# A change to a kernel

A Trainium2 kernel in raw Bass. Each change is traced through the code before it is run; then its result is given, and at the end why.

## The inputs

From the reference program:

~~~python
kernel_name = 'mk_seq_preln_d1_jaxref_r4_629980'
_drawn_inputs = setup_inputs
def setup_inputs(seed: int=0):
    np.random.seed(seed)
    _w = jnp.asarray
    def _L0_attn_setup():
        import jax, jax.numpy as jnp
        import numpy as np
        HID = 512
        HEADS = 16
        HD = HID // HEADS
        EPS = 1e-06
        def _heads(x, b, s):
            return x.reshape(b, s, HEADS, HD).transpose(0, 2, 1, 3)
        key = jax.random.key(seed)
        ks = jax.random.split(key, 9)
        s = 1.0 / np.sqrt(HID)
        return {'hidden_states': jax.random.normal(ks[0], (4, 1024, HID), jnp.float32), 'q_w': jax.random.normal(ks[1], (HID, HID), jnp.float32) * s, 'q_b': jnp.zeros((HID,), jnp.float32), 'k_w': jax.random.normal(ks[2], (HID, HID), jnp.float32) * s, 'k_b': jnp.zeros((HID,), jnp.float32), 'v_w': jax.random.normal(ks[3], (HID, HID), jnp.float32) * s, 'v_b': jnp.zeros((HID,), jnp.float32), 'o_w': jax.random.normal(ks[4], (HID, HID), jnp.float32) * s, 'o_b': jnp.zeros((HID,), jnp.float32)}
    _L0_attn_in = _L0_attn_setup()
    def _L0_ffn_setup():
        import math
        import jax, jax.numpy as jnp
        import numpy as np
        NUM_EXPERTS = 8
        TOP_K = 2
        CAP_FACTOR = 1.25
        D_MODEL = 512
        D_HIDDEN = 2048
        B, S = (4, 512)
        key = jax.random.key(seed)
        ks = jax.random.split(key, 6)
        x = jax.random.normal(ks[0], (B, S, D_MODEL), dtype=jnp.float32)
        gating_w = jax.random.normal(ks[1], (D_MODEL, NUM_EXPERTS), dtype=jnp.float32) * (1.0 / math.sqrt(D_MODEL))
        w1 = jax.random.normal(ks[2], (NUM_EXPERTS, D_MODEL, D_HIDDEN), dtype=jnp.float32) * (1.0 / math.sqrt(D_MODEL))
        b1 = jnp.zeros((NUM_EXPERTS, D_HIDDEN), dtype=jnp.float32)
        w2 = jax.random.normal(ks[3], (NUM_EXPERTS, D_HIDDEN, D_MODEL), dtype=jnp.float32) * (1.0 / math.sqrt(D_HIDDEN))
        b2 = jnp.zeros((NUM_EXPERTS, D_MODEL), dtype=jnp.float32)
        return {'x': x, 'gating_w': gating_w, 'w1': w1, 'b1': b1, 'w2': w2, 'b2': b2}
    _L0_ffn_in = _L0_ffn_setup()
    _d = {'L0_attn_hidden_states': _L0_attn_in['hidden_states'], 'L0_attn_q_w': _L0_attn_in['q_w'], 'L0_attn_q_b': _L0_attn_in['q_b'], 'L0_attn_k_w': _L0_attn_in['k_w'], 'L0_attn_k_b': _L0_attn_in['k_b'], 'L0_attn_v_w': _L0_attn_in['v_w'], 'L0_attn_v_b': _L0_attn_in['v_b'], 'L0_attn_o_w': _L0_attn_in['o_w'], 'L0_attn_o_b': _L0_attn_in['o_b'], 'L0_ffn_gating_w': _L0_ffn_in['gating_w'], 'L0_ffn_w1': _L0_ffn_in['w1'], 'L0_ffn_b1': _L0_ffn_in['b1'], 'L0_ffn_w2': _L0_ffn_in['w2'], 'L0_ffn_b2': _L0_ffn_in['b2']}
    _x0 = _d['L0_attn_hidden_states']
    _d['L0_attn_hidden_states'] = jax.random.normal(jax.random.fold_in(jax.random.key(seed), 1), (4, 1024, 512), dtype=_x0.dtype)
    del _x0
    return _d
def setup_inputs(seed=0):
    import zlib
    import numpy as np
    out = dict(_drawn_inputs(seed))
    spreads = {'L0_attn_q_b': (0.0, 0.685),
     'L0_attn_k_b': (0.0, 0.8),
     'L0_attn_v_b': (0.0, 0.1),
     'L0_attn_o_b': (0.0, 0.1),
     'L0_ffn_b1': (0.0, 0.1),
     'L0_ffn_b2': (0.0, 0.1)}
    factors = {'L0_attn_q_w': 3.376}
    for name, (base, spread) in spreads.items():
        noise = np.random.default_rng([zlib.crc32(name.encode()), seed]).standard_normal(out[name].shape)
        drawn = base * np.exp(spread * noise) if base else spread * noise
        out[name] = jnp.asarray(drawn.astype(out[name].dtype))
    for name, factor in factors.items():
        out[name] = (out[name] * factor).astype(out[name].dtype)
    return out
~~~

## The kernel

This version passes the check below. Parts that the changes do not touch are left out, as marked.

~~~python
from contextlib import ExitStack
import concourse.bass as bass
from concourse import mybir
F32 = mybir.dt.float32
F32R = mybir.dt.float32r
I32 = mybir.dt.int32
ALU = mybir.AluOpType
ACT = mybir.ActivationFunctionType
AX = mybir.AxisListType
P = 128
HEAD_DIM = 32
LN_EPS = 1e-5
# ... lines 13 to 16 left out
PAD = 1024
PAD_SLOTS = 512
def moe_block(nc, x_in, wq_t, bq, wk_t, bk, wv_t, bv, wo_t, bo, gate_w, w1, b1, w2, b2, out):
    B, S, D = x_in.shape
    E, _, HID = w1.shape
    T = B * S
    NT = S // P
    NTILES = B * NT
    KC = D // P
    G = KC
    HPG = P // HEAD_DIM
    CAP = T * TOP_K * CAPACITY_NUM // (E * CAPACITY_DEN)
    STRIDE = CAP + P
    SLOTS = E * STRIDE
    BT = 4
    TT = BT * P
    MC = HID // P
    PAIRS = MC // 2
    HB = S // 512
    R = NT * E
    TPE = 3
    XRING = 4
    RRING = 3
    QUADS = 4
# ... lines 41 to 44 left out
    normed = nc.dram_tensor("normed", [T + PAD, D], F32).ap()
    normed_t = normed[0:T, :].rearrange("(b t p) d -> b t p d", b=B, p=P)
    normed_quads = normed.rearrange("t (b r) -> (t b) r", b=QUADS)
    QUAD = P // QUADS
    x_quads = nc.dram_tensor("x_quads", [NTILES, QUADS * P * P], F32).ap()
    a_quads = nc.dram_tensor("a_quads", [NTILES, QUADS * P * P], F32).ap()
    table = nc.dram_tensor("slot_table", [SLOTS + PAD_SLOTS, 2], F32).ap()
    ctx = ExitStack()
    with ctx:
        def sb(name, shape, dt=F32, scope=ctx):
            return scope.enter_context(nc.sbuf_tensor(name, shape, dt))
        def sem(name):
            return ctx.enter_context(nc.semaphore(name))
# ... lines 58 to 62 left out
        ident = sb("ident", [P, P])
        plan_f = sb("plan_f", [P, 10, E + 1])
        half_i = sb("half_i", [P, E], I32)
        early = sb("early", [P, 1])
        plan = sb("plan", [P, E], I32)
        FOURS, EXTRA, BEFORE, PACKED, COUNT, THREES, WHOLE, FIRST, ALL, SHORT = range(10)
        rows_f = sb("rows_f", [P, 4, E, TPE])
        jgrid = sb("jgrid", [P, E, TPE])
        rows = sb("rows", [P, E + 1, TPE, 2], I32)
        grid_i = sb("grid_i", [P, 2, E, TPE], I32)
        b1_all = sb("b1_all", [P, E, MC])
        b1_cur = sb("b1_cur", [P, MC])
        b2_cur = sb("b2_cur", [P, D])
# ... lines 76 to 85 stand in the diff
        DE = D + E
        whi["k"], wlo["k"] = sa("wk_hi", [P, KC, D], F32R), sa("wk_lo", [P, KC, D], F32R)
        whi["v"], wlo["v"] = sa("wv_hi", [P, KC, DE], F32R), sa("wv_lo", [P, KC, DE], F32R)
        xt_hi = sa("xt_hi", [P, KC, S], F32R)
        xt_lo = sa("xt_lo", [P, KC, S], F32R)
        whi["q"], wlo["q"] = sa("wq_hi", [P, KC, D], F32R), sa("wq_lo", [P, KC, D], F32R)
        xn = sa("xn", [P, 2, D])
# ... lines 93 to 105 left out
        with ExitStack() as before_attention:
            stage = sb("stage", [P, 2, 2048], F32, before_attention)
# ... lines 108 to 142 left out
        tabinit_i = sa("tabinit_i", [P, SLOTS // P], I32)
        tabinit = sa("tabinit", [P, SLOTS // P, 2])
        padinit_i = sa("padinit_i", [P, PAD_SLOTS // P], I32)
        padinit = sa("padinit", [P, PAD_SLOTS // P, 2])
        tok_id = sa("tok_id", [P, T // P], I32)
        ei = sa("ei", [P, E], I32)
# ... lines 149 to 157 left out
        base = sa("base", [P, E, NT + 1])
        m = sa("m", [P, 11, NT])
        slot_i = sa("slot_i", [P, 2, 2, NT], I32)
        rec = sa("rec", [P, 2, 2, NT, 2])
        RM, RS, G1, G2, I1, I2, VA, VB, SA, SB, WS = range(11)
        n_ = sem
# ... lines 164 to 204 left out
        ids_done = n_("ids_done")
# ... lines 206 to 263 left out
        def quad_tokens(row):
            return row.rearrange("p (q i) -> p q i", i=QUAD)
        def turned_rows(k):
            return xq[:].rearrange("p h (a k i) -> p k (h a) i", a=QUADS, k=KC)[:, k]
        def chunk(row, k):
            return row.rearrange("p (i k) -> p k i", k=KC)[:, k]
# ... lines 270 to 273 left out
        def carry(eng):
            eng.sem_inc(carrier, 1)
        def tiles_of(eng, e):
            n = eng.value_load(plan[0:1, slice(e, e + 1) if isinstance(e, int) else bass.ds(e, 1)],
                               min_val=0, max_val=1024 * (TPE * E + 1) + 1023)
            return (n >> 4) & 3, (n >> 2) & 3, n & 3, n >> 10
        def threes_of(eng, e):
            n = eng.value_load(plan[0:1, bass.ds(e, 1)], min_val=0, max_val=1024 * (TPE * E + 1) + 1023)
# ... lines 282 to 284 left out
        def alloc_b():
            names = {}
            def b(name, shape, dt=F32):
                names[name] = sb(name, shape, dt, pb)
            def raw(name, shape):
                with ExitStack() as over:
                    names[name] = sb(name, shape, F32, over)
# ... lines 292 to 296 left out
            b("xg", [P, BT, D])
# ... lines 298 to 300 left out
            raw("w2_raw", [P, MC, D])
            b("w2_lo", [P, MC, D], F32R)
            b("w2_hi", [P, MC, D], F32R)
            b("ys", [P, BT, D])
            b("xq", [P, BT, D])
# ... lines 306 to 309 left out
        w1_raw, w2_raw = nb["w1_raw"], nb["w2_raw"]
        xg, et_hi, et_lo, h32, h_hi, h_lo = (nb[k] for k in ("xg", "et_hi", "et_lo", "h32", "h_hi", "h_lo"))
        ys, xq = nb["ys"], nb["xq"]
        w1_landed = [n_(f"w1_landed{j}") for j in range(PAIRS)]
        w2_landed = [n_(f"w2_landed{j}") for j in range(PAIRS)]
        w1_split_hi, w1_ready = n_("w1_split_hi"), n_("w1_ready")
        w2_split_hi, w2_ready = n_("w2_split_hi"), n_("w2_ready")
# ... lines 317 to 324 stand in the diff
        et_full, et_split_hi, et_ready = n_("et_full"), n_("et_split_hi"), n_("et_ready")
        h_full, h32_done, h_split_hi, h_ready = n_("h_full"), n_("h32_done"), n_("h_split_hi"), n_("h_ready")
        mm2_done, y_full = n_("mm2_done"), n_("y_full")
        y_set, y_done = n_("y_set"), n_("y_done")
        ctx.enter_context(pb)
        h_bank = bank[1:3]
        et_bank = bank[3:5]
        y_bank = [bank[i] for i in (0, 5, 6, 7)]
        LAG = 2
        TRIMMED = 14
        TURN_AT = {12 + h: h for h in range(BT)}
# ... lines 336 to 338 left out
        Y_AT = {10 + h: h for h in range(BT)}
# ... lines 340 to 342 left out
        def _(sp):
# ... lines 344 to 353 left out
            def send_x(v):
                sp.wait_ge(xn_done, v + 1)
                sp.dma_start(x_quads[v].rearrange("(b p r) -> p b r", b=QUADS, p=P),
                             xn[:, v % 2, :].rearrange("p (b r) -> p b r", b=QUADS)).then_inc(x_sent, 16)
# ... lines 358 to 360 left out
            def send_a(v):
                sp.wait_ge(at_done, v + 1)
                sp.dma_start(a_quads[v].rearrange("(b p r) -> p b r", b=QUADS, p=P),
                             at[:, v % 2, :].rearrange("p (b r) -> p b r", b=QUADS)).then_inc(a_sent, 16)
# ... lines 365 to 383 left out
            def store_pads():
                sp.wait_ge(dconst_done, 3)
                zeros = zrow[:].unsqueeze(1).to_broadcast([P, PAD // P, D])
                sp.dma_start(normed[T:T + PAD, :].rearrange("(r p) d -> p r d", p=P), zeros).then_inc(zrow_stored, 16)
                sp.dma_start(out[T:T + PAD, :].rearrange("(r p) d -> p r d", p=P), zeros).then_inc(zrow_stored, 16)
                sp.dma_start(table[0:SLOTS, :].rearrange("(p s) c -> p s c", p=P), tabinit[:]).then_inc(tab_stored, 16)
                sp.dma_start(table[SLOTS:SLOTS + PAD_SLOTS, :].rearrange("(p s) c -> p s c", p=P), padinit[:]) \
# ... lines 391 to 401 left out
            with nc.allow_non_contiguous_dma(reason="512 biases"):
# ... lines 403 to 406 left out
            def load_w1(e, j):
                w1v = w1[e] if isinstance(e, int) else w1[bass.ds(e, 1)].rearrange("a d h -> (a d) h")
                sp.dma_start(w1_raw[:, :, 256 * j:256 * (j + 1)],
                             w1v[:, 256 * j:256 * (j + 1)].rearrange("(p c) h -> p c h", c=KC)) \
                    .then_inc(w1_landed[j], 16)
            def load_w2(e, j):
                w2v = w2[e] if isinstance(e, int) else w2[bass.ds(e, 1)].rearrange("a h d -> (a h) d")
                sp.dma_start(w2_raw[:, 2 * j:2 * j + 2, :],
                             w2v[256 * j:256 * (j + 1), :].rearrange("(c p) d -> p c d", p=P)) \
                    .then_inc(w2_landed[j], 16)
            def load_b2(e):
                b2v = b2[e:e + 1, :] if isinstance(e, int) else b2[bass.ds(e, 1), :]
                sp.dma_start(b2_cur[:], b2v.rearrange("a d -> (a d)").partition_broadcast(P)).then_inc(b2_landed, 16)
            for t in range(1, STEPS):
# ... lines 421 to 424 left out
                if t == 4:
                    load_matrix(3, wo_t)
                    with nc.allow_non_contiguous_dma(reason="biases laid out by partition"):
# ... lines 428 to 445 left out
                if t in EARLY_LOADS:
                    load_w1(0, EARLY_LOADS[t])
                if t == EARLY_W2:
                    sp.wait_ge(num_full, NTILES - NT)
                    load_w2(0, 0)
                    load_b2(0)
            sp.wait_ge(num_full, NTILES)
            load_w2(0, 1)
            store_normed(NTILES - 2)
            store_normed(NTILES - 1)
            load_w1(0, 4)
            load_w2(0, 2)
            load_w1(0, 5)
            load_w2(0, 3)
            load_w1(0, 6)
            load_w2(0, 4)
            load_w1(0, 7)
# ... lines 463 to 483 stand in the diff
            nc.gpsimd.memset(headmask[:], 1.0).then_inc(const_set, 1)
            nc.gpsimd.memset(upper[:], 1.0).then_inc(const_set, 1)
            nc.gpsimd.memset(nhalf[:], -0.5).then_inc(const_set, 1)
            nc.gpsimd.iota(tabinit_i[:], [[1, SLOTS // P]], base=0, channel_multiplier=SLOTS // P).then_inc(ids_done, 1)
            nc.gpsimd.iota(tok_id[:], [[P, T // P]], base=0, channel_multiplier=1).then_inc(ids_done, 1)
            nc.gpsimd.iota(ei[:], [[1, E]], base=0, channel_multiplier=0).then_inc(ids_done, 1)
# ... lines 490 to 496 stand in the diff
            nc.gpsimd.affine_select(out=ident[:], in_=ident[:], compare_op=ALU.not_equal, fill=1.0, base=0,
                                    pattern=[[-1, P]], channel_multiplier=1).then_inc(const_done, 1)
            nc.gpsimd.affine_select(out=headmask[:], in_=headmask[:], compare_op=ALU.is_ge, fill=0.0, base=0,
                                    pattern=[[-HEAD_DIM, HPG], [0, HEAD_DIM]], channel_multiplier=1).then_inc(mask_cut, 1)
            nc.gpsimd.affine_select(out=upper[:], in_=upper[:], compare_op=ALU.is_ge, fill=0.0, base=-1,
                                    pattern=[[1, P]], channel_multiplier=-1).then_inc(const_done, 1)
            pool.wait_ge(mask_cut, 1)
            nc.gpsimd.affine_select(out=headmask[:], in_=headmask[:], compare_op=ALU.is_ge, fill=0.0,
                                    base=HEAD_DIM - 1, pattern=[[HEAD_DIM, HPG], [0, HEAD_DIM]],
                                    channel_multiplier=-1).then_inc(const_done, 1)
# ... lines 507 to 510 left out
                nc.gpsimd.tensor_tensor(out_, tmp_, nhalf[:], ALU.pow).then_inc(ready, 1)
                pool.wait_ge(ready, v + 1)
            def load_table(e, t):
                at_ = (slice(e, e + 1) if isinstance(e, int) else bass.ds(e, 1),
                       slice(t, t + 1) if isinstance(t, int) else bass.ds(t, 1))
                first = pool.value_load(rows[0:1, at_[0], at_[1], 0], min_val=0, max_val=SLOTS + PAD_SLOTS - 3 * P)
                last = pool.value_load(rows[0:1, at_[0], at_[1], 1], min_val=0, max_val=SLOTS + PAD_SLOTS - P)
                carry(pool)
# ... lines 519 to 535 stand in the diff
                for h in range(BT):
                    nc.gpsimd.indirect_dma_start(
                        out=xg[:, h, :], out_offset=None, in_=normed,
# ... lines 539 to 557 stand in the diff
                pool.wait_ge(tabs_copied, 1)
            def hold_table(g):
                pool.wait_ge(tabg_landed, 32 * (g + 1))
                carry(pool)
                nc.gpsimd.tensor_copy(tab_m[:], tab_g[:]).then_inc(tabm_copied, 1)
                pool.wait_ge(tabm_copied, g)
                carry(pool)
            def keep_table(g):
                for h in range(BT):
                    pool.wait_ge(added[h], 16 * g)
                carry(pool)
                nc.gpsimd.tensor_copy(tab_s[:], tab_m[:]).then_inc(tabs_copied, 1)
                pool.wait_ge(tabs_copied, g + 1)
                carry(pool)
            def add_previous(g):
                for i, h in enumerate(Y_ORDER):
                    pool.wait_ge(y_done, BT * g + i + 1)
                    carry(pool)
                    nc.gpsimd.indirect_dma_start(
                        out=out, out_offset=bass.IndirectOffsetOnAxis(ap=tab_s[:, h, 0:1].bitcast(I32), axis=0),
                        in_=ys[:, h, :], in_offset=None, compute_op=ALU.add, bounds_check=T - 1, oob_is_err=False,
                    ).then_inc(added[h], 16)
            def scatter(b, part):
                pool.wait_ge(rec_done, b + 1)
                c, first = part // 2, NT // 2 * (part % 2)
                for i in range(first, first + NT // 2):
                    nc.gpsimd.indirect_dma_start(
                        out=table, out_offset=bass.IndirectOffsetOnAxis(ap=slot_i[:, b % 2, c, i:i + 1], axis=0),
                        in_=rec[:, b % 2, c, i, :], in_offset=None, bounds_check=SLOTS - 1, oob_is_err=False,
# ... lines 587 to 591 left out
            def norm_scale_2(v, part):
                one = slice(v, v + 1)
                pool.wait_ge(mv2_done, v + 1)
                nc.gpsimd.tensor_scalar(ve2[:, one], mv2[:, v, 1:2], part, LN_EPS, ALU.mult, ALU.add).then_inc(ve2_done, 1)
# ... lines 596 to 598 left out
                nc.gpsimd.tensor_scalar(shift2[:, one], mv2[:, v, 0:1], rstd2[:, one], -1.0, ALU.mult, ALU.mult) \
                    .then_inc(shift2_done, 1)
            def mean_2(v):
                pool.wait_ge(x1_done, v + 1)
                nc.gpsimd.tensor_scalar(mv2[:, v, 0:1], sum2[:, v:v + 1], 1.0 / D, None, ALU.mult).then_inc(mean2_done, 1)
            for t in range(STEPS):
# ... lines 605 to 618 left out
                if v is not None:
                    one = slice(v, v + 1)
                    norm_scale(v, mv_done, mv[:, v, 1:2], ve[:, one], rstd[:, one], ve_done, rstd_done)
                    nc.gpsimd.tensor_tensor(std[:, one], ve[:, one], rstd[:, one], ALU.mult).then_inc(std_done, 1)
# ... lines 623 to 631 left out
                if t == EARLY_TABLE:
                    nc.gpsimd.dma_start(tab_g[:], table[0:TT, :].rearrange("(h p) c -> p h c", p=P)).then_inc(tabg_landed, 32)
                if t == EARLY_TABLE + 2:
# ... lines 635 to 637 left out
                    pool.wait_ge(tabg_landed, 32)
                if t in EARLY_GATHERS:
                    for h in EARLY_GATHERS[t]:
                        nc.gpsimd.indirect_dma_start(
                            out=xg[:, h, :], out_offset=None, in_=normed[0:EARLY_BATCHES * S, :],
                            in_offset=bass.IndirectOffsetOnAxis(ap=tab_g[:, h, 0:1].bitcast(I32), axis=0),
# ... lines 644 to 654 left out
                pool.wait_ge(x1_stored[i], 16 * (NTILES // 2))
            pool.wait_ge(zrow_stored, 32)
            pool.wait_ge(plan_ready, 1)
            load_table(0, 0)
            gather_second()
            hold_table(1)
            pool.wait_ge(gathered_rows, 32 * BT)
            pool.wait_ge(et_full, 2 * KC + 1)
            def tile(g, e, t):
                load_table(e, t)
                add_previous(g)
                gather_next(g)
                keep_table(g)
                hold_table(g + 1)
            def expert(e):
                _, _, extra, before = tiles_of(pool, e)
                with pool.Fori(0, TPE - 1) as t:
                    with pool.If(t < extra):
                        tile(before + t, e, t + 1)
                tile(before + extra, e + 1, 0)
            with pool.Fori(0, E) as e:
                expert(e)
# ... lines 677 to 683 stand in the diff
            def matrix_hi(m, half):
                act.wait_ge(st_landed[2 * (m % 2) + half], 16 * (m // 2 + 1))
                nc.scalar.activation(whi[MATRICES[m]][:, 2 * half:2 * half + 2, 0:D], matrix_half(m, half), ACT.Copy) \
                    .then_inc(st_hi, 1)
            act.sem_inc(h32_done, 2)
            def split_hi(src, dst, done):
                nc.scalar.activation(dst, src[:].rearrange("p (c t) -> p c t", c=KC), ACT.Copy).then_inc(done, 1)
# ... lines 691 to 698 left out
            def rows_hi(g, k):
# ... lines 700 to 703 left out
                else:
                    act.wait_ge(et_turned, BT * g)
# ... lines 706 to 711 left out
            def b1_load(e, before):
                src = b1_all[:, e, :] if isinstance(e, int) else b1_all[:, bass.ds(e, 1), :].rearrange("p a c -> p (a c)")
                act.wait_ge(h32_done, MC * before + 2)
                carry(act)
                nc.scalar.activation(b1_cur[:], src, ACT.Copy).then_inc(b1_copied, 1)
                act.wait_ge(b1_copied, e + 1)
                carry(act)
            def relu(g, mm):
                act.wait_ge(h_full, MC * g + mm + 1)
                act.wait_ge(h_ready, MC * g + mm + 1)
                nc.scalar.activation(h32[:, mm % 2, :], h_bank[mm % 2][:], ACT.Relu, bias=b1_cur[:, mm:mm + 1]) \
                    .then_inc(h32_done, 1)
            def tile(e, g, final, last):
                split = final and not last
                for mm in range(4, MC):
# ... lines 727 to 733 left out
                tile_end(e, g, split, last)
            def tile_end(e, g, split, last):
                if last:
                    return
                act.wait_ge(h_full, MC * (g + 1))
# ... lines 739 to 778 left out
            for t in range(STEPS):
# ... lines 780 to 830 left out
                if t == EARLY_TABLE + 1:
                    act.wait_ge(q_full, N_ATT)
                    act.wait_ge(kvd_done, 2 * B)
                    nc.scalar.activation(xg[:], zrow[:].unsqueeze(1).to_broadcast([P, BT, D]), ACT.Copy).then_inc(xg_cleared, 1)
# ... lines 835 to 884 left out
            for mm in range(2, MC):
# ... lines 886 to 891 left out
            def expert(e, last):
                _, _, extra, before = tiles_of(act, e)
                with act.Fori(0, TPE - 1) as t:
                    with act.If(t < extra):
                        tile(e, before + t, False, False)
                tile(e, before + extra, True, last)
            with act.Fori(0, E - 1) as e:
# ... lines 899 to 901 left out
        def _(dve):
            ve_ = nc.vector
            dve.sem_inc(h_ready, 2)
            dve.sem_inc(et_ready, 1)
            dve.sem_inc(et_turned, BT)
            dve.sem_inc(y_done, BT)
            ve_.memset(ones[:], 1.0).then_inc(ones_set, 1)
            ve_.memset(zrow[:], 0.0).then_inc(dconst_done, 1)
            ve_.memset(padinit[:], 0.0)
            ve_.memset(tabinit[:], 0.0).then_inc(base_zeroed, 1)
            ve_.memset(pair_v[:, 512:V0 + DE], 0.0).then_inc(half_zeroed, 1)
            ve_.memset(pair_o[:, O0:512], 0.0).then_inc(half_zeroed, 1)
            ve_.memset(vx[:, :, :, P:P + 1], 1.0)
            ve_.memset(base[:, :, NT], 0.0).then_inc(base_zeroed, 1)
# ... lines 916 to 934 stand in the diff
                dve.wait_ge(st_hi, 2 * m + half + 1)
                ve_.tensor_tensor(wlo[MATRICES[m]][:, two, 0:D], matrix_half(m, half),
                                  whi[MATRICES[m]][:, two, 0:D].bitcast(F32), ALU.subtract).then_inc(st_lo, 1)
            def split_lo(src, dst, hi, done):
                ve_.tensor_tensor(dst, src[:].rearrange("p (c t) -> p c t", c=KC), hi.bitcast(F32),
                                  ALU.subtract).then_inc(done, 1)
            def w1_lo_part(e, j):
                dve.wait_ge(w1_split_hi, PAIRS * e + j + 1)
                cols = slice(256 * j, 256 * (j + 1))
                ve_.tensor_tensor(w1_lo[:, :, cols], w1_raw[:, :, cols], w1_hi[:, :, cols].bitcast(F32),
                                  ALU.subtract).then_inc(w1_ready, 1)
            def w2_lo_part(e, j):
                dve.wait_ge(w2_split_hi, PAIRS * e + j + 1)
                two = slice(2 * j, 2 * j + 2)
# ... lines 949 to 955 stand in the diff
                dve.wait_ge(et_split_hi, KC * g + k + 1)
                if isinstance(g, int):
                    src = h_bank[k % 2] if g == 0 else et_bank[k % 2]
                    ve_.tensor_tensor(et_lo[:, k, :], src[:], et_hi[:, k, :].bitcast(F32), ALU.subtract) \
                        .then_inc(et_ready, 1)
                else:
                    ve_.tensor_tensor(quad_tokens(et_lo[:, k, :]), turned_rows(k),
                                      quad_tokens(et_hi[:, k, :]).bitcast(F32), ALU.subtract).then_inc(et_ready, 1)
            def y_weighted(g):
                dve.wait_ge(y_set, BT * (g + 1))
                for i, h in enumerate(Y_ORDER):
                    if i < 2:
                        dve.wait_ge(y_full, 2 * g + i + 1)
                    else:
                        dve.wait_ge(mm2_done, MC * (g + 1) + 4)
                    ve_.scalar_tensor_tensor(out=ys[:, h, :], in0=y_bank[h][:], scalar=tab_s[:, h, 1:2], in1=ys[:, h, :],
                                             op0=ALU.mult, op1=ALU.add).then_inc(y_done, 1)
            def hidden(g, mm):
                v = MC * g + mm
                dve.wait_ge(h32_done, v + 3)
                dve.wait_ge(mm2_done, v + 1)
# ... lines 977 to 980 left out
            def tile(e, g, final, last):
                split = final and not last
                for mm in range(4, MC):
# ... lines 984 to 988 left out
                    if mm in TURN_AT and not last:
                        next_turned(g, TURN_AT[mm])
                tile_end(e, g, split, last)
            def tile_end(e, g, split, last):
                if last:
# ... lines 994 to 1013 left out
            def quads_turned(dst, src):
                return ve_.transpose(dst.rearrange("p (k i a) -> p k a i", k=KC, a=QUADS),
                                     src.rearrange("p (a j k) -> p k a j", a=QUADS, k=KC))
            def normalize_x(v):
# ... lines 1018 to 1020 left out
                ve_.tensor_scalar(xn[:, v % 2, :], xb[:, v % XRING, :], mv[:, v, 0:1], rstd[:, v:v + 1],
                                  ALU.subtract, ALU.mult).then_inc(xn_done, 1)
# ... lines 1023 to 1029 left out
            def state(b):
# ... lines 1031 to 1035 left out
                for g in range(G):
                    ve_.scalar_tensor_tensor(out=kvb[:, g, :], in0=bvb[:, P * g:P * (g + 1)], scalar=ks[:, b % 2, g:g + 1],
                                             in1=acc[g // 2][:, g % 2, 0:P], op0=ALU.mult, op1=ALU.add) \
# ... lines 1039 to 1043 left out
                ve_.tensor_tensor(kvd[:, b % 2, :, 0:P], kvb[:], hm.unsqueeze(1).to_broadcast([P, G, P]), ALU.mult) \
                    .then_inc(kvd_done, 1)
                ve_.tensor_tensor(kvd[:, b % 2, :, P:P + HPG], ks[:, b % 2, :].unsqueeze(2).to_broadcast([P, G, HPG]),
                                  headmask[:, :, 0].unsqueeze(1).to_broadcast([P, G, HPG]), ALU.mult) \
                    .then_inc(kvd_done, 1)
            def residual(v):
# ... lines 1050 to 1056 left out
                else:
                    ve_.scalar_tensor_tensor(out=x1[:, v % 2, :], in0=pair_o[:, O0:O0 + D], scalar=1.0,
                                             in1=xr[:, v % RRING, :], op0=ALU.mult, op1=ALU.add,
                                             accum_out=sum2[:, v:v + 1]).then_inc(x1_done, 1)
                dve.wait_ge(std_done, v + 1)
                ve_.scalar_tensor_tensor(out=lgs[:, v, :], in0=lgx[:, v, :], scalar=std[:, v:v + 1],
                                         in1=pair_o[:, O0 + D:O0 + DE], op0=ALU.mult, op1=ALU.add).then_inc(lgs_done, 1)
# ... lines 1064 to 1090 left out
            def attention(v):
                dve.wait_ge(num_full, v + 1)
                sides = ((bank[6][:, 0:(G - 1) * W], slice(0, G - 1)), (z_cols(v), slice(G - 1, G)))
# ... lines 1094 to 1103 left out
                for src, gs in sides:
                    ng = gs.stop - gs.start
                    ins = ve_.tensor_tensor(
                        at[:, v % 2, P * gs.start:P * gs.stop].rearrange("p (g h c) -> p g h c", h=HPG, c=HEAD_DIM),
                        src.rearrange("p (g c) -> p g c", c=W)[:, :, 0:P].rearrange("p g (h c) -> p g h c", h=HPG),
                        zi[:, 1, gs, :].unsqueeze(3).to_broadcast([P, ng, HPG, HEAD_DIM]), ALU.mult)
# ... lines 1110 to 1129 left out
            def route_logits(b):
                step, k = stepper(b, 0)
                tiles = slice(NT * b, NT * (b + 1))
# ... lines 1133 to 1136 left out
                step(ve_.tensor_tensor(lg[:], over(0), wide(dm[:]), ALU.mult))
                step(ve_.tensor_tensor(lg[:], lg[:], over(1), ALU.add))
                step(ve_.tensor_tensor(lg[:], lg[:], lgs[:, tiles, :], ALU.add))
                step(ve_.tensor_tensor(lg[:], lg[:], wide(rstd2[:, tiles]), ALU.mult))
# ... lines 1141 to 1143 left out
            def choose(step, c):
                step(ve_.tensor_reduce(col(G1 + c), gt[:], AX.X, ALU.max))
                step(ve_.tensor_tensor(tmp[:, 0], gt[:], wide(col(G1 + c)), ALU.not_equal))
                step(ve_.scalar_tensor_tensor(out=tmp[:, 0], in0=tmp[:, 0], scalar=float(E), in1=efw, op0=ALU.mult,
                                              op1=ALU.add))
            def route_gates(b):
# ... lines 1150 to 1153 left out
                step(ve_.tensor_tensor(gt[:], gt[:], wide(col(WS)), ALU.mult))
                choose(step, 0)
                assert k[1] == PARTS[1]
            def route_choices(b):
# ... lines 1158 to 1160 left out
                step(ve_.scalar_tensor_tensor(out=gt[:], in0=oh[:, 0], scalar=-2.0, in1=gt[:], op0=ALU.mult,
# ... lines 1162 to 1167 left out
            def route_positions(b):
                step, k = stepper(b, 3)
                step(ve_.tensor_copy(totals[:, :, 0], base[:, :, NT]))
# ... lines 1171 to 1173 left out
                step(ve_.tensor_tensor_scan(base[:].rearrange("p e t -> p (e t)"), keep[:].rearrange("p e t -> p (e t)"),
                                            totals[:].rearrange("p e t -> p (e t)"), 0.0, ALU.mult, ALU.add))
                ve_.tensor_tensor(pos[:].rearrange("p t e -> p e t"),
                                  cum_bank(b)[:, 0:R].rearrange("p (t e) -> p e t", e=E), base[:, :, 0:NT],
# ... lines 1178 to 1183 left out
                if b == EARLY_BATCHES - 1:
                    ve_.tensor_scalar(early[:], base[:, 0, NT:NT + 1], float(TT), None, ALU.min).then_inc(early_done, 1)
                    dve.wait_ge(early_done, 1)
            def route_records(b):
# ... lines 1188 to 1191 left out
                step(ve_.tensor_tensor(tmp[:], pos[:].unsqueeze(1).to_broadcast([P, 2, NT, E]), oh[:], ALU.mult))
                step(ve_.tensor_reduce(both(SA), tmp[:], AX.X, ALU.add))
                step(ve_.tensor_scalar(both(VA), both(SA), float(CAP), float(SLOTS), ALU.is_ge, ALU.mult))
                step(ve_.tensor_tensor(both(SA), both(SA), both(VA), ALU.add))
                step(ve_.scalar_tensor_tensor(out=slot_i[:, b % 2], in0=both(I1), scalar=float(STRIDE), in1=both(SA),
                                              op0=ALU.mult, op1=ALU.add))
                step(ve_.tensor_tensor(rec[:, b % 2, :, :, 1], both(G1),
                                       col(WS).unsqueeze(1).to_broadcast([P, 2, NT]), ALU.mult))
                ids = tok_id[:, b * NT:(b + 1) * NT].unsqueeze(1).to_broadcast([P, 2, NT])
                ve_.tensor_copy(rec[:, b % 2, :, :, 0].bitcast(I32), ids).then_inc(rec_done, 1)
                assert k[1] == PARTS[4], k[1]
            def x_lo(src, v):
                cols = slice(P * (v % NT), P * (v % NT + 1))
# ... lines 1205 to 1209 left out
            for t in range(STEPS):
# ... lines 1211 to 1221 left out
                if t == GATES:
                    dve.wait_ge(small_landed, 80)
                    ve_.tensor_tensor(gw[:, :, E:2 * E], gw[:, :, 0:E], bot[:].unsqueeze(2).to_broadcast([P, KC, E]),
                                      ALU.mult).then_inc(gwb_done, 1)
# ... lines 1226 to 1231 left out
                if t == QUERY - 1:
                    dve.wait_ge(small_landed, 80)
                    ve_.tensor_scalar(bq_neg[:], bqt[:], -1.0, None, ALU.mult).then_inc(bq_ready, 1)
# ... lines 1235 to 1329 left out
            fours, extra, threes = plan_f[:, FOURS, 0:E], plan_f[:, EXTRA, 0:E], plan_f[:, THREES, 0:E]
            planning(ve_.memset(plan_f[:], 0.0))
            planning(ve_.memset(plan_f[:, BEFORE, 0:1], 1.0))
            planning(ve_.tensor_scalar(rows_of, base[:, :, NT], float(CAP), None, ALU.min))
# ... lines 1334 to 1336 left out
            for blocks, test in ((3, ALU.is_gt), (4, ALU.is_le), (6, ALU.is_gt), (7, ALU.is_gt), (8, ALU.is_le),
                                 (8, ALU.is_le), (9, ALU.is_gt)):
                planning(ve_.scalar_tensor_tensor(out=fours, in0=rows_of, scalar=float(blocks * P), in1=fours,
                                                  op0=test, op1=ALU.add))
            for blocks in (4, 8):
                planning(ve_.scalar_tensor_tensor(out=extra, in0=rows_of, scalar=float(blocks * P), in1=extra,
# ... lines 1343 to 1346 left out
            planning(ve_.scalar_tensor_tensor(out=threes, in0=extra, scalar=1.0, in1=fours, op0=ALU.add,
                                              op1=ALU.subtract))
            whole, first, all_, short = (plan_f[:, c, 0:E] for c in (WHOLE, FIRST, ALL, SHORT))
            planning(ve_.tensor_scalar(half_i[:], rows_of, float(P - 1), None, ALU.add))
            planning(ve_.tensor_scalar(half_i[:], half_i[:], 6, 1, ALU.logical_shift_right, ALU.bitwise_and))
# ... lines 1352 to 1354 left out
            planning(ve_.tensor_tensor(first, threes, whole, ALU.subtract))
            planning(ve_.scalar_tensor_tensor(out=short, in0=whole, scalar=float(-TPE), in1=first, op0=ALU.add,
                                              op1=ALU.mult))
            planning(ve_.tensor_scalar(short, short, float(TPE), None, ALU.add))
            planning(ve_.tensor_scalar(first, fours, float(TT), None, ALU.mult))
            planning(ve_.scalar_tensor_tensor(out=all_, in0=threes, scalar=float(3 * P), in1=first, op0=ALU.mult,
                                              op1=ALU.add))
            packed = plan_f[:, PACKED, 0:E]
            planning(ve_.tensor_scalar(packed, plan_f[:, BEFORE, 0:E], 1024.0, 4.0, ALU.mult, ALU.add))
            planning(ve_.scalar_tensor_tensor(out=packed, in0=whole, scalar=64.0, in1=packed, op0=ALU.mult, op1=ALU.add))
            planning(ve_.scalar_tensor_tensor(out=packed, in0=short, scalar=256.0, in1=packed, op0=ALU.mult, op1=ALU.add))
            planning(ve_.scalar_tensor_tensor(out=packed, in0=extra, scalar=5.0, in1=packed, op0=ALU.mult, op1=ALU.add))
            planning(ve_.scalar_tensor_tensor(out=packed, in0=fours, scalar=12.0, in1=packed, op0=ALU.mult, op1=ALU.add))
            wide_threes = threes.unsqueeze(2).to_broadcast([P, E, TPE])
            planning(ve_.tensor_tensor(rows_f[:, 1], jgrid[:], wide_threes, ALU.subtract))
            planning(ve_.tensor_scalar(rows_f[:, 1], rows_f[:, 1], 0.0, None, ALU.max))
            planning(ve_.scalar_tensor_tensor(out=rows_f[:, 0], in0=rows_f[:, 1], scalar=float(P), in1=rows_f[:, 0],
                                              op0=ALU.mult, op1=ALU.add))
            planning(ve_.tensor_tensor(rows_f[:, 2], jgrid[:], wide_threes, ALU.is_ge))
            planning(ve_.tensor_tensor(rows_f[:, 0], rows_f[:, 0], first.unsqueeze(2).to_broadcast([P, E, TPE]), ALU.add))
            planning(ve_.tensor_tensor(rows_f[:, 1], rows_f[:, 2], all_.unsqueeze(2).to_broadcast([P, E, TPE]), ALU.mult))
            planning(ve_.tensor_tensor(rows_f[:, 0], rows_f[:, 0], rows_f[:, 1], ALU.subtract))
            planning(ve_.scalar_tensor_tensor(out=rows_f[:, 3], in0=rows_f[:, 0], scalar=float(-SLOTS), in1=rows_f[:, 2],
                                              op0=ALU.add, op1=ALU.mult))
            planning(ve_.tensor_scalar(rows_f[:, 3], rows_f[:, 3], float(SLOTS + 3 * P), None, ALU.add))
# ... lines 1380 to 1383 left out
            for mm in range(6, MC):
# ... lines 1385 to 1387 left out
            def expert(e, last):
                _, _, extra_, before = tiles_of(dve, e)
                with dve.Fori(0, TPE - 1) as t:
                    with dve.If(t < extra_):
                        tile(e, before + t, False, False)
                tile(e, before + extra_, True, last)
            with dve.Fori(0, E - 1) as e:
# ... lines 1395 to 1397 left out
        def _(pe):
            mm_ = nc.tensor.matmul
            pe.sem_inc(mm2_done, 4)
            pe.sem_inc(et_full, 1)
            def warm(times, cols=P):
                for _ in range(times):
# ... lines 1404 to 1408 left out
            def product(out_, left, right, n, first=True, last=True, matrix=None, shared=False, begun=None):
                for c in range(n):
# ... lines 1411 to 1414 left out
                    ins = mm_(out_, lh, rh, start=(first and c == 0), stop=False, skip_group_check=shared)
# ... lines 1416 to 1418 left out
                    ins = mm_(out_, ll, rh, start=False, stop=(last and c == n - 1), skip_group_check=shared)
# ... lines 1420 to 1425 left out
            def second_turned(g, k0):
                if k0 == 0:
                    pe.wait_ge(gathered_rows, 32 * BT)
                pe.wait_ge(et_ready, KC * g + k0 + 1)
                for k in (k0, k0 + 1):
                    for h in range(BT):
                        ins = nc.tensor.transpose(et_bank[k % 2][:, P * h:P * (h + 1)], chunk(xg[:, h, :], k), ident[:])
                    ins.then_inc(et_full, 1)
            def rows_turned_early(k):
                if k == 0:
                    pe.wait_ge(gathered_rows, 16 * BT)
                    pe.wait_ge(qp_done, N_ATT)
                    pe.wait_ge(v_done, NTILES)
                if k >= 2:
                    pe.wait_ge(et_ready, k)
                for h in range(BT):
                    ins = nc.tensor.transpose(h_bank[k % 2][:, P * h:P * (h + 1)], chunk(xg[:, h, :], k), ident[:])
                ins.then_inc(et_full, 1)
            def first_layer(e, g, s, cols_, begun=None):
                if s % 2 == 0:
                    pe.wait_ge(w1_ready, PAIRS * e + s // 2 + 1)
                pe.wait_ge(h32_done, MC * g + s + 1)
                if s == 0:
                    pe.wait_ge(et_ready, KC * g + KC + 1)
                cols = slice(P * s, P * (s + 1))
                product(h_bank[s % 2][:, 0:cols_], lambda k: (w1_hi[:, k, cols], w1_lo[:, k, cols]),
                        lambda k: (et_hi[:, k, 0:cols_], et_lo[:, k, 0:cols_]), KC, begun=begun).then_inc(h_full, 1)
            def hidden_ready(e, g, n):
                if n % 2 == 0:
                    pe.wait_ge(w2_ready, PAIRS * e + n // 2 + 1)
                pe.wait_ge(h_ready, MC * g + n + 3)
                if n == 0 and not (isinstance(g, int) and g == 0):
                    pe.wait_ge(y_done, BT * (g + 1))
            def block_product(n, h):
                toks = slice(P * h, P * (h + 1))
                return product(y_bank[h][:], lambda k: (h_hi[:, n % 4, toks], h_lo[:, n % 4, toks]),
                               lambda k: (w2_hi[:, n, :], w2_lo[:, n, :]), 1, first=(n == 0), last=(n == MC - 1))
            def fourth_block(e, g, n):
                hidden_ready(e, g, n)
                ins = block_product(n, Y_ORDER[0])
                if n == MC - 1:
                    ins.then_inc(y_full, 1)
            def three_blocks(e, g, n):
# ... lines 1469 to 1471 left out
                ins.then_inc(mm2_done, 1)
            def last_pair(e, g):
                n = MC - 2
# ... lines 1475 to 1481 left out
                mid.then_inc(mm2_done, 1)
                ins.then_inc(mm2_done, 1)
            def second_layer(e, g, n):
                fourth_block(e, g, n)
                if n < MC - 2:
                    three_blocks(e, g, n)
                elif n == MC - 1:
                    last_pair(e, g)
            def tile(e, g, t, threes, whole, short):
                for s in range(MC + LAG):
                    with pe.If(t >= threes):
                        if s < MC:
                            first_layer(e, g, s, TT)
                        if s >= LAG:
                            fourth_block(e, g, s - LAG)
# ... lines 1497 to 1558 left out
            for t in range(STEPS):
# ... lines 1560 to 1636 left out
                if v is not None:
# ... lines 1638 to 1645 left out
                    for g in range(G):
                        first = KV0[g // 2] + (P + 1) * (g % 2)
# ... lines 1648 to 1680 left out
            with nc.Fori(0, E, engines=[pe.engine], head_slot={pe.engine: 0}) as e:
                _, threes, extra, before = tiles_of(pe, e)
# ... lines 1683 to 1708 left out
~~~

## The check

Each version is built for the chip and then run in the instruction-level simulator with its race detector on. The run must end, and the outputs must be finite and agree with the reference within bounds. A version can fail by a data race, a semaphore race, a deadlock, NaN or inf, wrong values, a read of memory that it has not written, or a refusal by the build. The simulator fills memory that was never written with NaN and refuses most reads of bytes that still belong to an earlier tile.

## Change 1, to the kernel above

~~~diff
--- before.py
+++ after.py
@@ -76,10 +76,6 @@
         tab_g = sb("tab_g", [P, BT, 2])
         tab_m = sb("tab_m", [P, BT, 2])
         tab_s = sb("tab_s", [P, BT, 2])
-        tab_q = sb("tab_q", [P, BT * QUADS])
-        quad_rows = sb("quad_rows", [P, BT * QUADS], I32)
-        quad_i = sb("quad_i", [P, 2], I32)
-        quad_f = sb("quad_f", [P, 1])
         pa = ExitStack()
         sa = lambda name, shape, dt=F32: sb(name, shape, dt, pa)
         whi, wlo = {}, {}
@@ -317,8 +313,9 @@
         b1_landed, b1_copied = n_("b1_landed"), n_("b1_copied")
         b2_landed = n_("b2_landed")
         tabg_landed, tabs_copied = n_("tabg_landed"), n_("tabs_copied")
-        tabq_landed, tabm_copied, quads_done = n_("tabq_landed"), n_("tabm_copied"), n_("quads_done")
+        tabm_copied = n_("tabm_copied")
         et_turned = n_("et_turned")
+        spread_done = n_("spread_done")
         gathered_rows = n_("gathered_rows")
         gathered = [n_(f"gathered{i}") for i in range(BT)]
         added = [n_(f"added{i}") for i in range(BT)]
@@ -463,21 +460,42 @@
             for j in range(5, PAIRS):
                 load_w2(0, j)
             sp.wait_ge(plan_ready, 1)
+            def spread(g):
+                for h in range(BT):
+                    sp.wait_ge(gathered[h], 16 * g)
+                sp.wait_ge(et_turned, BT * g)
+                carry(sp)
+                for a in range(QUADS):
+                    for b in range(QUADS):
+                        sp.dma_start(xg[QUAD * b:QUAD * (b + 1), :, P * a:P * (a + 1)],
+                                     xq[QUAD * a:QUAD * (a + 1), :, P * b:P * (b + 1)]).then_inc(spread_done, 16)
+            def next_weights(e, g, s):
+                if s < MC:
+                    sp.wait_ge(h_full, MC * g + s + 1)
+                    carry(sp)
+                    load_w1(e + 1, s // 2)
+                if s > LAG:
+                    sp.wait_ge(mm2_done, MC * g + s - LAG + 1 + 4)
+                    carry(sp)
+                    load_w2(e + 1, s // 2 - 1)
             with sp.Fori(0, E - 1) as e:
                 _, _, extra, before = tiles_of(sp, e)
+                with sp.Fori(0, TPE - 1) as t:
+                    with sp.If(t < extra):
+                        spread(before + t)
                 g = before + extra
-                for s in range(1, MC + LAG, 2):
-                    if s < MC:
-                        sp.wait_ge(h_full, MC * g + s + 1)
-                        carry(sp)
-                        load_w1(e + 1, s // 2)
-                    if s > LAG:
-                        sp.wait_ge(mm2_done, MC * g + s - LAG + 1 + 4)
-                        carry(sp)
-                        load_w2(e + 1, s // 2 - 1)
+                next_weights(e, g, 1)
+                next_weights(e, g, 3)
+                spread(g)
+                for s in range(5, MC + LAG, 2):
+                    next_weights(e, g, s)
                 sp.wait_ge(y_set, BT * (g + 1))
                 carry(sp)
                 load_b2(e + 1)
+            _, _, extra, before = tiles_of(sp, E - 1)
+            with sp.Fori(0, TPE - 1) as t:
+                with sp.If(t < extra):
+                    spread(before + t)
         @block.gpsimd
         def _(pool):
             nc.gpsimd.memset(ident[:], 0.0).then_inc(const_set, 1)
@@ -490,7 +508,6 @@
             nc.gpsimd.iota(padinit_i[:], [[1, PAD_SLOTS // P]], base=0, channel_multiplier=PAD_SLOTS // P).then_inc(ids_done, 1)
             nc.gpsimd.iota(grid_i[:, 0], [[0, E], [1, TPE]], base=0, channel_multiplier=0).then_inc(ids_done, 1)
             nc.gpsimd.iota(grid_i[:, 1], [[STRIDE, E], [3 * P, TPE]], base=0, channel_multiplier=0).then_inc(ids_done, 1)
-            nc.gpsimd.iota(quad_i[:, 0:1], [[0, 1]], base=0, channel_multiplier=1).then_inc(ids_done, 1)
             nc.gpsimd.memset(rows[:, E, :, 0:1], SLOTS).then_inc(const_set, 1)
             nc.gpsimd.memset(rows[:, E, :, 1:2], SLOTS + 3 * P).then_inc(const_set, 1)
             pool.wait_ge(const_set, 6)
@@ -519,17 +536,6 @@
                 nc.gpsimd.dma_start(tab_g[:, 0:3, :], table[bass.ds(first, 3 * P), :].rearrange("(h p) c -> p h c", p=P)) \
                     .then_inc(tabg_landed, 16)
                 nc.gpsimd.dma_start(tab_g[:, 3, :], table[bass.ds(last, P), :]).then_inc(tabg_landed, 16)
-                with nc.allow_non_contiguous_dma(reason="row numbers, by quadrant"):
-                    for b in range(QUADS):
-                        quad = slice(QUAD * b, QUAD * (b + 1))
-                        nc.gpsimd.dma_start(
-                            tab_q[quad, 0:3 * QUADS],
-                            table[bass.ds(first, 3 * P), 0:1].rearrange("(q i) c -> i (q c)", i=QUAD)) \
-                            .then_inc(tabq_landed, 16)
-                        nc.gpsimd.dma_start(
-                            tab_q[quad, 3 * QUADS:4 * QUADS],
-                            table[bass.ds(last, P), 0:1].rearrange("(q i) c -> i (q c)", i=QUAD)) \
-                            .then_inc(tabq_landed, 16)
             def gather_second():
                 pool.wait_ge(tabg_landed, 64)
                 pool.wait_ge(et_full, KC + 1)
@@ -539,19 +545,14 @@
                         in_offset=bass.IndirectOffsetOnAxis(ap=tab_g[:, h, 0:1].bitcast(I32), axis=0),
                     ).then_inc(gathered_rows, 16)
             def gather_next(g):
-                pool.wait_ge(tabq_landed, 128 * (g + 1))
-                pool.wait_ge(et_turned, BT * g)
-                carry(pool)
-                nc.gpsimd.tensor_scalar(quad_rows[:], tab_q[:].bitcast(I32), float(QUADS), quad_f[:], ALU.mult, ALU.add) \
-                    .then_inc(quads_done, 1)
-                pool.wait_ge(quads_done, g)
+                pool.wait_ge(tabg_landed, 32 * (g + 2))
+                pool.wait_ge(et_ready, KC * g + KC + 1)
                 carry(pool)
                 for h in range(BT):
-                    for a in range(QUADS):
-                        nc.gpsimd.indirect_dma_start(
-                            out=xg[:, h, P * a:P * (a + 1)], out_offset=None, in_=normed_quads,
-                            in_offset=bass.IndirectOffsetOnAxis(ap=quad_rows[:, QUADS * h + a:QUADS * h + a + 1], axis=0),
-                        ).then_inc(gathered[h], 16)
+                    nc.gpsimd.indirect_dma_start(
+                        out=xq[:, h, :], out_offset=None, in_=normed,
+                        in_offset=bass.IndirectOffsetOnAxis(ap=tab_g[:, h, 0:1].bitcast(I32), axis=0),
+                    ).then_inc(gathered[h], 16)
             def keep_first():
                 pool.wait_ge(gathered_rows, 16 * BT)
                 nc.gpsimd.tensor_copy(tab_s[:], tab_g[:]).then_inc(tabs_copied, 1)
@@ -677,7 +678,7 @@
             _, _, extra, before = tiles_of(pool, E - 1)
             add_previous(before + extra + 1)
             for h in range(BT):
-                pool.wait_ge(gathered[h], 64 * (before + extra))
+                pool.wait_ge(gathered[h], 16 * (before + extra))
                 pool.wait_ge(added[h], 16 * (before + extra + 1))
         @block.scalar
         def _(act):
@@ -916,19 +917,15 @@
             ve_.memset(keep[:, :, 1:NT + 1], 1.0).then_inc(base_zeroed, 1)
             ve_.memset(keep[:, :, 0], 0.0).then_inc(base_zeroed, 1)
             dve.wait_ge(base_zeroed, 4)
-            dve.wait_ge(ids_done, 7)
+            dve.wait_ge(ids_done, 6)
             ve_.tensor_scalar(tabinit[:, :, 0].bitcast(I32), tabinit_i[:], PAD_SLOTS - 1, T, ALU.bitwise_and,
                               ALU.bitwise_or).then_inc(dconst_done, 1)
             ve_.tensor_scalar(padinit[:, :, 0].bitcast(I32), padinit_i[:], PAD_SLOTS - 1, T + PAD_SLOTS,
                               ALU.bitwise_and, ALU.bitwise_or).then_inc(dconst_done, 1)
             ve_.tensor_copy(jgrid[:], grid_i[:, 0])
             ve_.tensor_copy(rows_f[:, 0], grid_i[:, 1])
-            ve_.tensor_scalar(quad_i[:, 1:2], quad_i[:, 0:1], 5, 3, ALU.logical_shift_right, ALU.bitwise_and) \
-                .then_inc(ids_done, 1)
-            dve.wait_ge(ids_done, 8)
-            ve_.tensor_copy(quad_f[:], quad_i[:, 1:2])
             ve_.tensor_copy(ef[:], ei[:]).then_inc(ids_done, 1)
-            dve.wait_ge(ids_done, 9)
+            dve.wait_ge(ids_done, 7)
             dve.wait_ge(const_done, 3)
             def matrix_lo(m, half):
                 two = slice(2 * half, 2 * half + 2)
@@ -949,7 +946,7 @@
                 ve_.tensor_tensor(w2_lo[:, two, :], w2_raw[:, two, :], w2_hi[:, two, :].bitcast(F32),
                                   ALU.subtract).then_inc(w2_ready, 1)
             def next_turned(g, h):
-                dve.wait_ge(gathered[h], 64 * g)
+                dve.wait_ge(spread_done, 16 * QUADS * QUADS * g)
                 ve_.transpose(xq[:, h, :].rearrange("p (a k i) -> p a k i", a=QUADS, k=KC),
                               xg[:, h, :].rearrange("p (a i k) -> p a k i", a=QUADS, k=KC)).then_inc(et_turned, 1)
             def rows_lo(g, k):
~~~

### Trace

1. The diff, hunk by hunk.
 - `tab_q`, `quad_rows`, `quad_i`, `quad_f` (SBUF) go.
 - Semaphores `tabq_landed` and `quads_done` go; `spread_done` comes.
 - SP gains `spread(g)`: 16 DMAs from `xq` to `xg`. The weight loads move into `next_weights`, and a tail loop covers expert E-1.
 - Pool loses one iota on `ids_done`.
 - `load_table` loses its eight `tab_q` DMAs.
 - `gather_next` now gathers whole rows into `xq` with offsets straight from `tab_g`, and waits on `tabg_landed` and `et_ready`.
 - The final pool wait on `gathered[h]` becomes 16 per tile.
 - DVE's `ids_done` thresholds become 6 and 7, and the `quad_f` ops go.
 - `next_turned` waits on `spread_done`.

2. `ids_done`. The remaining iotas are `tabinit_i`, `tok_id`, `ei`, `padinit_i` and two for `grid_i`, six in all, matching `dve.wait_ge(ids_done, 6)`. The `ef` copy makes 7. The `const_set` wait of 6 loses none of its increments. No printed line still names a removed tensor. `normed_quads` remains as an unused view.

3. Does the spread carry the same data? The old code put token `first + 32*(4h+a) + i`, columns `128b..`, at `xg[32b+i, h, 128a..]`, because `quad_f` was `p >> 5`. The new gather puts that token's full row at `xq[32a+i, h, :]`, and the DMA copies `xq[32a.., :, 128b..]` to `xg[32b.., :, 128a..]`. For a=1, b=2, i=0, row 32 and columns 256..383 land on partition 64 at columns 128..255, as before. Each element is named once, and partitions come from dim 0 on both sides.

4. `xq` reuse. `gather_next(g)` waits `et_ready >= KC*g + KC + 1`. With KC=4 and DVE's opening increment of 1, g=1 needs 9: tiles 0 and 1 are split. At g=2 it needs 13, so tile 2's four `rows_lo` reads of `xq` are done. ACT's reads come before those, since DVE waits on `et_split_hi`. The next transpose into `xq` waits `spread_done >= 256*g`, which is sixteen full DMAs per tile, so `spread` has finished reading. Closed.

5. `xg` reuse. `spread(1)` waits `gathered[h] >= 16` and `et_turned >= 4`, the latter given by DVE's opening increment. The early reader is PE's `second_turned`; the pool waits `et_full >= 2*KC + 1` before any `gather_next`, so `gathered` carries that order to SP. At g=2, `et_turned >= 8` means all four transposes of tile 1 have read `xg`. Ordered.

6. Can the counts on `spread_done` mix tiles? Spread g+1 cannot start before `et_turned` shows all four transposes of g, and each waited for the full 256*g. The same holds for `gathered[h]`: gather g+1 needs `et_ready` of tile g+1, which follows spread g. No mixing arises.

7. Deadlock? In a final tile SP runs `next_weights` for s=1 and 3, needing `h_full >= 16g+4` and `mm2_done >= 16g+6`, then `spread(g)`. DVE needs that spread only at mm=12 (`TURN_AT`), so the early slots do not depend on it. Pool reaches gather g after `add_previous(g)`, which needs only tile g-1's `y_done`, and after tile g's `et_ready`, which rests on spread g-1. For an expert with two extras SP does spreads `before`, `before+1`, then `before+2`, one per gather. In expert E-1 the last gather has no spread, and `if mm in TURN_AT and not last` has no transpose. The final wait, `16 * (before + extra)`, matches gathers 1 to before+extra. No cycle is visible.

8. `tabg_landed` at g=1: 32 from the early load, 32 from `load_table(0, 0)`, 32 from this tile, giving 96 = 32*(1+2). Right. The gather then reads fresh offsets.

9. `tab_g` as an offset operand. Previously the loop's gathers read `quad_rows`, a copy whose next rewrite waited `et_turned >= BT*g`, hence the completed earlier gathers. Now the DMAs read `tab_g[:, h, 0:1]` themselves. The question is what holds back the next write of `tab_g`. The pool order is `load_table(e, t)`, `add_previous(g)`, `gather_next(g)`, `keep_table(g)`, `hold_table(g + 1)`, then the next tile's `load_table`, whose first DMA is `dma_start(tab_g[:, 0:3, :], ...)`. The waits in between:
 - `keep_table(g)`: `added[h] >= 16*g`, the accumulates into `out`, issued before these gathers, then `tabs_copied`.
 - `hold_table(g+1)`: `tabg_landed >= 32*(g+2)`, already met, and `tabm_copied`.
 - `load_table`: two `value_load`s of `rows` and a `carry`.

 None waits on `gathered[h]`, on `spread_done`, or on a later `et_ready`.

10. Could queue order close this? The Trainium skill's DMA page states that two DMAs through the same engine or queue are not ordered and that only the full completion semaphore is an order. `added[h]` says nothing about a later gather. The skill does not say at which moment an indirect DMA takes its offsets, so a reading at descriptor generation would hide the hazard; no printed line promises that.

11. How other gathers are treated is consistent with the offsets belonging to the DMA. `keep_first` waits `gathered_rows >= 16*BT`, and `gathered_rows >= 32*BT` stands before the loop's first `load_table`. `keep_table` waits `added[h]` before rewriting `tab_s`, though the accumulate into `out` also gives a reason for that wait. So the trip from g=1 to g=2 is the first one uncovered: gather 1 reads `tab_g` while the tile-2 load may write it.

12. Weighing. The data mapping, the counts, and the `xq` and `xg` reuse all close. What remains is a write-after-read on `tab_g` between the gathers of one tile and the table load of the next, with no wait between them on any schedule. If offsets count as read until the DMA completes, the race detector should report it. The forecast is a data race, with some room for a pass should offsets be consumed at issue.

Verdict before the run: it fails with a data race (chance of passing: 37 in 100).

### Result

The version failed with a data race.

~~~text
RaceCondition: Single-core race (core 0)
WRITE(tab_g) without proper synchronization with prior op READ(tab_g) that updates gathered0 to 16, but this WRITE only waited on gathered0 >= 0. The current op is SDMA packets on SWDGE queue 0 (qPoolDynamic) engines 0,1,2,3,4,5,6,7,8,9,10,11,12,13,14,15 (#85 on engine 0).
Prior Instruction I-1715 :  PL DMACopy out=[dt.float32@xq_set:[[2048, 128], [1, 512]]] in=[dt.float32@normed_set:[[512, 5120], [1, 512]], dt.int32@tab_g_set:[[8, 128], [1, 1]], R[Pool_last_index_1713]] queue=qPoolDynamic mode=Copy oob_is_err=True cce_op=AluOpType.bypass single_packet=False ant_dge_precooked=False  update:S[gathered0]+=16
Current Instruction I-1783 :  PL DMACopy out=[dt.float32@tab_g_set:[[8, 128], [2, 3], [1, 2]], R64[Pool_bcreg0_lo:Pool_bcreg0_hi]] in=[dt.float32@slot_table_set:R[Pool_tmp_1781][[2, 128], [256, 3], [1, 2]], R64[Pool_bcreg0_lo:Pool_bcreg0_hi]] queue=qPoolDynamic mode=Copy oob_is_err=True cce_op=AluOpType.bypass single_packet=False ant_dge_precooked=False  update:S[tabg_landed]+=16
~~~

## Trying a fix

Step 9 of the trace already found this fault: I-1715 is a `gather_next` DMA reading `tab_g` and raising `gathered0` to 16, and I-1783 is the next tile's `load_table` DMA rewriting `tab_g`, having waited only for `gathered0 >= 0`. Pool must wait for all four gathers first.

~~~diff
--- before.py
+++ after.py
@@ -667,4 +667,6 @@
                 gather_next(g)
                 keep_table(g)
+                for h in range(BT):
+                    pool.wait_ge(gathered[h], 16 * g)
                 hold_table(g + 1)
             def expert(e):
~~~

Each `gathered[h]` reaches 16 * g after tile g's gather, so the next `load_table` follows all four reads of `tab_g`, and `hold_table` carries the waits onward. The gathers already issued need nothing later from Pool, so no cycle is added. The remaining risk is a second race, in the reuse of `xq` or `xg` or on `spread_done`, that the first stop hid; the counts for these close, so a pass is likely. Chance of passing: 82 in 100.

The patched version passed the check.

The run confirms that waiting for `gathered[h] >= 16 * g` orders the offset reads before the next `load_table`, and no second fault showed; the patched version was not run on a chip. The patch cures the fault and keeps the change whole. It gives up some overlap: the copy in `hold_table(g + 1)` only reads `tab_g`, yet now waits for the gathers too. The wait could stand after `hold_table(g + 1)`.

## Why change 1 failed

The deciding rule comes from the message: the offsets of an indirect DMA count as read until its completion increment.

Before the change the loop gathers used `quad_rows`, whose rewrite waited on `et_turned`. The reader of `tab_q` was covered by `quads_done`, and the loop's reader of `tab_g` was the copy in `hold_table`, covered by `tabm_copied`.

On a chip, harm is unclear: it turns on when the offsets are taken, and nothing orders DMAs across engines.

The trace in hindsight. The trace's forecast of a data race was right. Step 9 decided it by listing every wait between the gather and the next `load_table`, and step 11 holds: the trip from g=1 to g=2 is the one reported.

Step 3 has one wrong statement: "token `first + 32*(4h+a) + i`" holds only for h = 0 to 2, as a table row holding the token number; h = 3 starts at `last`. The mapping conclusion survives.

Step 10 is broader than the rule: within one queue of one engine, a later packet's write does come after an earlier packet's read. That does not close this case, because the offsets of an indirect DMA count as read until its completion increment.

The recounts hold: 9 and 13 for `et_ready`, 256 per tile for `spread_done`, 16g+6 for `mm2_done`, 96 for `tabg_landed`. The pass of the patched version agrees with steps 4 to 8.

The result settles step 10's doubt for the checker: offsets are not released at issue. It does not settle that for the chip.

To carry over. When a change makes an indirect DMA read its offsets directly from a table that is later rewritten, look for a wait between the two that follows, directly or through other waits, the DMA's own completion increment; a wait on the table's landing or on another DMA covers that read only if what it waits for itself comes after that increment.
